# A change to a kernel

A Trainium2 kernel in raw Bass. Each change is traced through the code before it is run; then its result is given, and at the end why.

## The inputs

The reference program's inputs, by name, type and shape:

~~~text
dense_ctx: float32 [512, 16]
ids: int32 [512, 39]
tbl_0: float32 [1000, 16]
tbl_1: float32 [12500, 16]
tbl_2: float32 [1000, 16]
tbl_3: float32 [12500, 16]
tbl_4: float32 [12500, 16]
tbl_5: float32 [12500, 16]
tbl_6: float32 [125000, 16]
tbl_7: float32 [1250, 16]
tbl_8: float32 [125000, 16]
tbl_9: float32 [12500, 16]
tbl_10: float32 [1250, 16]
tbl_11: float32 [12500, 16]
tbl_12: float32 [125000, 16]
tbl_13: float32 [12500, 16]
tbl_14: float32 [1000, 16]
tbl_15: float32 [125000, 16]
tbl_16: float32 [125000, 16]
tbl_17: float32 [1000, 16]
tbl_18: float32 [1250, 16]
tbl_19: float32 [1250, 16]
tbl_20: float32 [125000, 16]
tbl_21: float32 [1000, 16]
tbl_22: float32 [125000, 16]
tbl_23: float32 [12500, 16]
tbl_24: float32 [125000, 16]
tbl_25: float32 [12500, 16]
tbl_26: float32 [1250, 16]
tbl_27: float32 [12500, 16]
tbl_28: float32 [12500, 16]
tbl_29: float32 [1000, 16]
tbl_30: float32 [1000, 16]
tbl_31: float32 [12500, 16]
tbl_32: float32 [125000, 16]
tbl_33: float32 [1000, 16]
tbl_34: float32 [1000, 16]
tbl_35: float32 [12500, 16]
tbl_36: float32 [1250, 16]
tbl_37: float32 [12500, 16]
tbl_38: float32 [125000, 16]
W_top1: float32 [272, 512]
b_top1: float32 [512]
W_top2: float32 [512, 256]
b_top2: float32 [256]
W_top3: float32 [256, 1]
L0_rec_W0: float32 [1521, 128]
L0_rec_W1: float32 [4992, 128]
~~~

## The kernel

This version passes the check below.

~~~python
from contextlib import ExitStack
import concourse.bass as bass
from concourse import mybir
F32 = mybir.dt.float32
F32R = mybir.dt.float32r
BF16 = mybir.dt.bfloat16
I32 = mybir.dt.int32
ALU = mybir.AluOpType
ACT = mybir.ActivationFunctionType
P = 128
B, NF, D, O = 512, 39, 16, 128
CTX, H1, H2 = 16, 512, 256
TILE = 128
TILES = B // TILE
ROTS = NF // 2 + 1
RPT = P // NF
KT = -(-ROTS // RPT)
KROWS = [NF * min(RPT, ROTS - RPT * k) for k in range(KT)]
R = NF * RPT
COLS = 512
GROUPS = TILE * D // COLS
GB = COLS // D
BB = P // D
SUB = GB // BB
MX = NF + 1
PRING = 4
AHEAD = 3
SELS = KT + 1
GS = TILES * GROUPS
M1, M2 = H1 // P, H2 // P
def posted(q):
    return q - 1 if q and q != GROUPS else None
def early(q):
    return q % GROUPS == GROUPS - 1 and GROUPS < q < GS - 1
def turns():
    out = [("parts", 0, 0), ("parts", 0, 1)]
    for q in range(GS):
        if posted(q) is not None:
            out.append(("e", q - 1, 0))
        if early(q):
            out += [("parts", (q + 1) // GROUPS, half) for half in range(2)]
        if posted(q) is not None:
            out += [("z", q - 1, j) for j in range(SUB)]
        if q == GROUPS - 1 or q == GS - 1:
            out += [("e", q, 0)] + [("z", q, j) for j in range(SUB)]
        if q == GROUPS - 1:
            out += [("parts", 1, 0), ("parts", 1, 1)]
    return out
def ahead(q):
    return GROUPS if q < GROUPS else GS
def cin_tower(nc, A, out):
    ctx = ExitStack()
    with ctx:
        def sb(name, shape, dt=F32):
            return ctx.enter_context(nc.sbuf_tensor(name, shape, dt))
        def sem(name):
            return ctx.enter_context(nc.semaphore(name))
        ident = sb("ident", [P, P])
        ident16 = sb("ident16", [P, P], BF16)
        sel = sb("sel", [R, SELS, R], BF16)
        sel_m = sb("sel_m", [R, NF], BF16)
        own = sb("own", [P, BB])
        w0 = sb("w0", [R, KT, O])
        w0_hi = sb("w0_hi", [R, KT, O], F32R)
        w0_lo = sb("w0_lo", [R, KT, O], F32R)
        w0_mirror = sb("w0_mirror", [R, KT, O])
        w1 = sb("w1", [P, NF, O])
        wt1 = sb("wt1", [P, 2, H1])
        wt1_ctx = sb("wt1_ctx", [CTX, H1])
        wt2 = sb("wt2", [P, M1, H2])
        wt3 = sb("wt3", [P, M2])
        b1 = sb("b1", [P, M1])
        b2 = sb("b2", [P, M2])
        ctx_t = sb("ctx_t", [CTX, B])
        ids = sb("ids", [P, TILES, NF], I32)
        emb = sb("emb", [P, TILES, NF * D])
        rest = sb("rest", [P, D, NF])
        parts = sb("parts", [P, D, R], BF16)
        parts_t = [sb(f"parts_t{p}", [R, TILE, D], BF16) for p in range(2)]
        z_sb = [sb(f"z_sb{p}", [P, MX, TILE]) for p in range(2)]
        r2_sb = sb("r2_sb", [P, TILE])
        h1_sb = sb("h1_sb", [P, M1, TILE])
        h2_sb = sb("h2_sb", [P, M2, TILE])
        y_sb = sb("y_sb", [1, B])
        left = [sb(f"left{p}", [R, COLS]) for p in range(2)]
        pairs = [sb(f"pairs{p}", [R, COLS]) for p in range(PRING)]
        pairs_hi = [sb(f"pairs_hi{p}", [R, COLS], F32R) for p in range(PRING)]
        pairs_lo = [sb(f"pairs_lo{p}", [R, COLS], F32R) for p in range(PRING)]
        x1t_sb = sb("x1t_sb", [P, COLS])
        x1_sb = sb("x1_sb", [P, SUB, O])
        diag = [sb(f"diag{p}", [P, SUB, BB, MX]) for p in range(2)]
        bank = [ctx.enter_context(nc.psum_tensor(f"bank{n}", [P, 512], F32)) for n in range(8)]
        ps_sel = bank[0:AHEAD]
        ps_x = bank[3:5]
        ps_mlp = bank[5]
        ps_turn = bank[6:8]
        turn_order = turns()
        def turn_bank(*entry):
            return ps_turn[turn_order.index(entry) % 2]
        s_ids = sem("s_ids")
        s_const = sem("s_const")
        s_w0 = sem("s_w0")
        s_w1 = sem("s_w1")
        s_wt = sem("s_wt")
        s_w0_sum = sem("s_w0_sum")
        s_w0_hi = sem("s_w0_hi")
        s_w0_parts = sem("s_w0_parts")
        s_ones = sem("s_ones")
        s_gather = [sem(f"s_gather{t}") for t in range(TILES)]
        s_hi = sem("s_hi")
        s_rest = sem("s_rest")
        s_mid = sem("s_mid")
        s_parts = sem("s_parts")
        s_pt = sem("s_pt")
        s_parts_t0 = sem("s_parts_t0")
        s_parts_t1 = sem("s_parts_t1")
        s_sel = sem("s_sel")
        s_left = sem("s_left")
        s_pairs = sem("s_pairs")
        s_pairs_hi = sem("s_pairs_hi")
        s_pairs_lo = sem("s_pairs_lo")
        s_l1 = sem("s_l1")
        s_x1t = sem("s_x1t")
        s_xt = sem("s_xt")
        s_x1 = sem("s_x1")
        s_m = sem("s_m")
        s_diag = sem("s_diag")
        s_z = sem("s_z")
        s_z_sb = sem("s_z_sb")
        s_r2 = sem("s_r2")
        s_r2_sb = sem("s_r2_sb")
        s_h1 = sem("s_h1")
        s_h1_sb = sem("s_h1_sb")
        s_h2 = sem("s_h2")
        s_h2_sb = sem("s_h2_sb")
        s_y = sem("s_y")
        s_y_sb = sem("s_y_sb")
        s_out = sem("s_out")
        block = ctx.enter_context(nc.Block())
        @block.sync
        def _(sp):
            sp.dma_start(ids[:, :, :], A["ids"].rearrange("(t p) f -> p t f", p=P)).then_inc(s_ids, 16)
            sp.dma_start(ident16[:, :], A["ident16"].bitcast(BF16)).then_inc(s_const, 16)
            sp.dma_start(ident[:, :], A["ident"]).then_inc(s_const, 16)
            sp.dma_start(sel[:, :, :], A["sel"].bitcast(BF16)).then_inc(s_const, 16)
            sp.dma_start(sel_m[:, :], A["sel_m"].bitcast(BF16)).then_inc(s_const, 16)
            sp.dma_start(own[:, :], A["own"]).then_inc(s_const, 16)
            sp.dma_start(w0[:, :, :], A["w0"]).then_inc(s_w0, 16)
            sp.dma_start(w0_mirror[:, :, :], A["w0_mirror"]).then_inc(s_w0, 16)
            sp.dma_start(w1[:, :, :], A["w1"]).then_inc(s_w1, 16)
            sp.dma_start(wt1[:, :, :], A["wt1"]).then_inc(s_wt, 16)
            sp.dma_start(wt1_ctx[:, :], A["wt1_ctx"]).then_inc(s_wt, 16)
            sp.dma_start(wt2[:, :, :], A["wt2"]).then_inc(s_wt, 16)
            sp.dma_start(wt3[:, :], A["wt3"]).then_inc(s_wt, 16)
            sp.dma_start(b1[:, :], A["b1"]).then_inc(s_wt, 16)
            sp.dma_start(b2[:, :], A["b2"]).then_inc(s_wt, 16)
            sp.dma_start(ctx_t[:, :], A["ctx_t"]).then_inc(s_wt, 16)
            sp.wait_ge(s_y_sb, TILES)
            sp.dma_start(out.rearrange("b o -> o b"), y_sb[:, :]).then_inc(s_out, 16)
            sp.wait_ge(s_out, 16)
        @block.gpsimd
        def _(pool):
            pool.wait_ge(s_ids, 16)
            for t in range(TILES):
                for f in range(NF):
                    nc.gpsimd.indirect_dma_start(
                        out=emb[:, t, f * D:(f + 1) * D], out_offset=None, in_=A[f"tbl_{f}"],
                        in_offset=bass.IndirectOffsetOnAxis(ap=ids[:, t, f:f + 1], axis=0),
                    ).then_inc(s_gather[t], 16)
        @block.scalar
        def _(act):
            def split_hi(t):
                act.wait_ge(s_gather[t], 16 * NF)
                if t:
                    act.wait_ge(s_pt, 2 * t)
                nc.scalar.copy(parts[:, :, 0:NF], emb[:, t, :].rearrange("b (m d) -> b d m", d=D)).then_inc(s_hi, 1)
            def split_mid(t):
                act.wait_ge(s_rest, t + 1)
                nc.scalar.copy(parts[:, :, NF:2 * NF], rest[:, :, :]).then_inc(s_mid, 1)
            def take_parts_t1(t):
                act.wait_ge(s_pt, 2 * t + 2)
                ps = turn_bank("parts", t, 1)[0:R, :].bitcast(BF16)
                nc.scalar.copy(parts_t[t % 2][:, :, D // 2:D].rearrange("r b d -> r d b"),
                               ps.rearrange("r (d b) -> r d b", b=TILE)).then_inc(s_parts_t1, 1)
            def take_left(q):
                act.wait_ge(s_sel, q * SELS + 1)
                if q >= 2:
                    act.wait_ge(s_pairs, (q - 1) * KT)
                nc.scalar.copy(left[q % 2][:, :], ps_sel[q * SELS % AHEAD][0:R, :]).then_inc(s_left, 1)
            def pair_hi(n):
                r = KROWS[n % KT]
                act.wait_ge(s_pairs, n + 1)
                if n >= PRING:
                    act.wait_ge(s_l1, n - PRING + 1)
                nc.scalar.copy(pairs_hi[n % PRING][0:r, :], pairs[n % PRING][0:r, :]).then_inc(s_pairs_hi, 1)
            def take_x1t(q):
                act.wait_ge(s_l1, (q + 1) * KT)
                nc.scalar.copy(x1t_sb[:, :], ps_x[q % 2][:, :]).then_inc(s_x1t, 1)
            def take_x1(q):
                act.wait_ge(s_xt, q + 1)
                nc.scalar.copy(x1_sb[:, :, :], ps_x[q % 2][:, :].rearrange("p (j o) -> p j o", j=SUB)).then_inc(s_x1, 1)
            def take_z(q, j):
                act.wait_ge(s_z, q * SUB + j + 1)
                t, g = divmod(q, GROUPS)
                b0 = g * GB + j * BB
                nc.scalar.copy(z_sb[t % 2][:, :, b0:b0 + BB].rearrange("n m b -> n b m"),
                               turn_bank("z", q, j)[:, 0:BB * MX].rearrange("n (b m) -> n b m", m=MX)).then_inc(s_z_sb, 1)
            def take_r2(t):
                act.wait_ge(s_r2, t + 1)
                nc.scalar.copy(r2_sb[:, :], ps_mlp[:, 0:TILE]).then_inc(s_r2_sb, 1)
            def take_h1(t):
                act.wait_ge(s_h1, t + 1)
                for m in range(M1):
                    last = nc.scalar.activation(h1_sb[:, m, :], ps_mlp[:, m * TILE:(m + 1) * TILE], ACT.Relu,
                                                bias=b1[:, m:m + 1])
                last.then_inc(s_h1_sb, 1)
            def take_h2(t):
                act.wait_ge(s_h2, t + 1)
                for m in range(M2):
                    last = nc.scalar.activation(h2_sb[:, m, :], ps_mlp[:, m * TILE:(m + 1) * TILE], ACT.Relu,
                                                bias=b2[:, m:m + 1])
                last.then_inc(s_h2_sb, 1)
            def take_y(t):
                act.wait_ge(s_y, t + 1)
                nc.scalar.copy(y_sb[:, t * TILE:(t + 1) * TILE], ps_mlp[0:1, 0:TILE]).then_inc(s_y_sb, 1)
            act.wait_ge(s_wt, 16 * 7)
            split_hi(0)
            split_mid(0)
            take_parts_t1(0)
            take_left(0)
            hi = 0
            for q in range(GS):
                for k in range(KT):
                    while hi < min(q * KT + k + AHEAD, ahead(q) * KT):
                        pair_hi(hi)
                        hi += 1
                    if posted(q) is not None:
                        if k == 0:
                            take_x1t(q - 1)
                        if k == 1:
                            take_x1(q - 1)
                        if k >= KT - SUB:
                            take_z(q - 1, k - (KT - SUB))
                    if early(q):
                        t = (q + 1) // GROUPS
                        if k == 0:
                            split_hi(t)
                        if k == 1:
                            split_mid(t)
                        if k == 3:
                            take_parts_t1(t)
                    if k == KT - AHEAD and q + 1 < ahead(q):
                        take_left(q + 1)
                    if q == GROUPS and k == 1:
                        take_h1(0)
                    if q == GROUPS and k == 4:
                        take_h2(0)
                    if q == GROUPS + 1 and k == 0:
                        take_y(0)
                    t, g = q // GROUPS - 1, q % GROUPS
                    if t >= 1:
                        if g == 2 and k == 6:
                            take_r2(t)
                        if g == 3 and k == 1:
                            take_h1(t)
                        if g == 3 and k == 4:
                            take_h2(t)
                        if g == 3 and k == 6:
                            take_y(t)
                if q in (GROUPS - 1, GS - 1):
                    take_x1t(q)
                    take_x1(q)
                    for j in range(SUB):
                        take_z(q, j)
                if q == GROUPS - 1:
                    split_hi(1)
                    split_mid(1)
                    take_r2(0)
                    take_parts_t1(1)
                    take_left(q + 1)
            take_r2(TILES - 1)
            take_h1(TILES - 1)
            take_h2(TILES - 1)
            take_y(TILES - 1)
        @block.vector
        def _(dve):
            def split_rest(t):
                dve.wait_ge(s_hi, t + 1)
                nc.vector.tensor_tensor(rest[:, :, :], emb[:, t, :].rearrange("b (m d) -> b d m", d=D),
                                        parts[:, :, 0:NF], ALU.subtract).then_inc(s_rest, 1)
            def split_lo(t):
                dve.wait_ge(s_mid, t + 1)
                dve.wait_ge(s_rest, t + 1)
                nc.vector.tensor_tensor(parts[:, :, 2 * NF:3 * NF], rest[:, :, :], parts[:, :, NF:2 * NF],
                                        ALU.subtract).then_inc(s_parts, 1)
            def take_parts_t0(t):
                dve.wait_ge(s_pt, 2 * t + 1)
                ps = turn_bank("parts", t, 0)[0:R, :].bitcast(BF16)
                nc.vector.tensor_copy(parts_t[t % 2][:, :, 0:D // 2].rearrange("r b d -> r d b"),
                                      ps.rearrange("r (d b) -> r d b", b=TILE)).then_inc(s_parts_t0, 1)
            def multiply(n):
                q, k = divmod(n, KT)
                r, s = KROWS[k], q * SELS + k + 1
                dve.wait_ge(s_sel, s + 1)
                if k == 0:
                    dve.wait_ge(s_left, q + 1)
                if n >= PRING:
                    dve.wait_ge(s_pairs_hi, n - PRING + 1)
                    dve.wait_ge(s_pairs_lo, n - PRING + 1)
                nc.vector.tensor_tensor(pairs[n % PRING][0:r, :], ps_sel[s % AHEAD][0:r, :],
                                        left[q % 2][0:r, :], ALU.mult).then_inc(s_pairs, 1)
            def pair_lo(n):
                r = KROWS[n % KT]
                dve.wait_ge(s_pairs_hi, n + 1)
                dve.wait_ge(s_pairs, n + 1)
                if n >= PRING:
                    dve.wait_ge(s_l1, n - PRING + 1)
                nc.vector.tensor_tensor(pairs_lo[n % PRING][0:r, :], pairs[n % PRING][0:r, :],
                                        pairs_hi[n % PRING][0:r, :].bitcast(F32), ALU.subtract).then_inc(s_pairs_lo, 1)
            def spread(q, j):
                if j == 0:
                    dve.wait_ge(s_m, q + 1)
                if q >= 2:
                    dve.wait_ge(s_z, (q - 2) * SUB + j + 1)
                e_m = turn_bank("e", q, 0)[:, j * NF:(j + 1) * NF].unsqueeze(1)
                nc.vector.tensor_tensor(diag[q % 2][:, j, :, 0:NF], e_m.to_broadcast([P, BB, NF]),
                                        own[:, :].unsqueeze(2).to_broadcast([P, BB, NF]),
                                        ALU.mult).then_inc(s_diag, 1)
            dve.wait_ge(s_const, 16 * 5)
            for p in range(2):
                nc.vector.tensor_copy(diag[p][:, :, :, NF:MX],
                                      own[:, :].unsqueeze(1).unsqueeze(3).to_broadcast([P, SUB, BB, 1]),
                                      ).then_inc(s_ones, 1)
            dve.wait_ge(s_w0, 16 * 2)
            nc.vector.tensor_tensor(w0[:, :, :], w0[:, :, :], w0_mirror[:, :, :], ALU.add).then_inc(s_w0_sum, 1)
            dve.wait_ge(s_w0_sum, 1)
            nc.vector.tensor_copy(w0_hi[:, :, :], w0[:, :, :]).then_inc(s_w0_hi, 1)
            dve.wait_ge(s_w0_hi, 1)
            nc.vector.tensor_tensor(w0_lo[:, :, :], w0[:, :, :], w0_hi[:, :, :].bitcast(F32),
                                    ALU.subtract).then_inc(s_w0_parts, 1)
            split_rest(0)
            split_lo(0)
            take_parts_t0(0)
            made = low = 0
            for q in range(GS):
                for k in range(KT):
                    while made < min(q * KT + k + AHEAD + 1, ahead(q) * KT):
                        multiply(made)
                        made += 1
                        if low < made - 1:
                            pair_lo(low)
                            low += 1
                    if made == ahead(q) * KT and low < made:
                        pair_lo(low)
                        low += 1
                    if posted(q) is not None and k < 2:
                        for j in range(SUB // 2):
                            spread(q - 1, k * (SUB // 2) + j)
                    if early(q):
                        t = (q + 1) // GROUPS
                        if k == 0:
                            split_rest(t)
                        if k == 1:
                            split_lo(t)
                        if k == 2:
                            take_parts_t0(t)
                if q in (GROUPS - 1, GS - 1):
                    for j in range(SUB):
                        spread(q, j)
                if q == GROUPS - 1:
                    split_rest(1)
                    split_lo(1)
                    take_parts_t0(1)
        @block.tensor
        def _(pe):
            def take_turn(*entry):
                e = turn_order.index(entry)
                if e >= 2:
                    kind, n, j = turn_order[e - 2]
                    if kind == "parts":
                        pe.wait_ge(s_parts_t1 if j else s_parts_t0, n + 1)
                    elif kind == "e":
                        pe.wait_ge(s_diag, (n + 1) * SUB)
                    else:
                        pe.wait_ge(s_z_sb, n * SUB + j + 1)
                return ps_turn[e % 2]
            def transpose_parts(t, half):
                if half == 0:
                    pe.wait_ge(s_parts, t + 1)
                ps = take_turn("parts", t, half)[0:R, :].bitcast(BF16)
                for d in range(D // 2):
                    last = nc.tensor.transpose(ps[:, d * TILE:(d + 1) * TILE],
                                               parts[:, half * (D // 2) + d, :], ident16[:, :])
                last.then_inc(s_pt, 1)
            def select(s):
                q, c = divmod(s, SELS)
                t, g = divmod(q, GROUPS)
                if c == 0 and g == 0:
                    pe.wait_ge(s_parts_t0, t + 1)
                    pe.wait_ge(s_parts_t1, t + 1)
                if s >= AHEAD:
                    q2, c2 = divmod(s - AHEAD, SELS)
                    if c2 == 0:
                        pe.wait_ge(s_left, q2 + 1)
                    else:
                        pe.wait_ge(s_pairs, q2 * KT + c2)
                rows = KROWS[c - 1] if c else R
                nc.tensor.matmul(ps_sel[s % AHEAD][0:rows, :], sel[:, c, 0:rows],
                                 parts_t[t % 2][:, g * GB:(g + 1) * GB, :].rearrange("r b d -> r (b d)"),
                                 start=True, stop=True).then_inc(s_sel, 1)
            def layer1(q, k):
                n, r = q * KT + k, KROWS[k]
                if k == 0 and q >= 2:
                    pe.wait_ge(s_x1, q - 1)
                hi, lo = pairs_hi[n % PRING][0:r, :], pairs_lo[n % PRING][0:r, :]
                pe.wait_ge(s_pairs_hi, n + 1)
                nc.tensor.matmul(ps_x[q % 2][:, :], w0_lo[0:r, k, :], hi, start=(k == 0), stop=False)
                nc.tensor.matmul(ps_x[q % 2][:, :], w0_hi[0:r, k, :], hi, start=False, stop=False)
                pe.wait_ge(s_pairs_lo, n + 1)
                nc.tensor.matmul(ps_x[q % 2][:, :], w0_hi[0:r, k, :], lo, start=False,
                                 stop=(k == KT - 1)).then_inc(s_l1, 1)
            def turn_x1(q):
                pe.wait_ge(s_x1t, q + 1)
                for j in range(SUB):
                    last = nc.tensor.transpose(ps_x[q % 2][:, j * O:(j + 1) * O], x1t_sb[:, j * P:(j + 1) * P],
                                               ident[:, :])
                last.then_inc(s_xt, 1)
            def turn_e(q):
                t, g = divmod(q, GROUPS)
                ps = take_turn("e", q, 0)
                for j in range(SUB):
                    b0 = g * GB + j * BB
                    last = nc.tensor.matmul(ps[:, j * NF:(j + 1) * NF],
                                            parts_t[t % 2][:, b0:b0 + BB, :].rearrange("r b d -> r (b d)"), sel_m[:, :],
                                            start=True, stop=True)
                last.then_inc(s_m, 1)
            def interact(q, j):
                if j == 0:
                    pe.wait_ge(s_x1, q + 1)
                pe.wait_ge(s_diag, q * SUB + j + 1)
                nc.tensor.matmul(take_turn("z", q, j)[:, 0:BB * MX], x1_sb[:, j, :],
                                 diag[q % 2][:, j, :, :].rearrange("p b m -> p (b m)"),
                                 start=True, stop=True).then_inc(s_z, 1)
            def layer2(t, m0, m1):
                if m0 == 0:
                    pe.wait_ge(s_z_sb, (t + 1) * (GROUPS * SUB))
                    if t:
                        pe.wait_ge(s_y_sb, t)
                for m in range(m0, m1):
                    last = nc.tensor.matmul(ps_mlp[:, 0:TILE], w1[:, m, :], z_sb[t % 2][:, m, :],
                                            start=(m == 0), stop=(m == NF - 1))
                if m1 == NF:
                    last.then_inc(s_r2, 1)
            def hidden1(t):
                pe.wait_ge(s_r2_sb, t + 1)
                for m in range(M1):
                    o, w = ps_mlp[:, m * TILE:(m + 1) * TILE], slice(m * P, (m + 1) * P)
                    nc.tensor.matmul(o, wt1[:, 0, w], z_sb[t % 2][:, NF, :], start=True, stop=False)
                    nc.tensor.matmul(o, wt1[:, 1, w], r2_sb[:, :], start=False, stop=False)
                    last = nc.tensor.matmul(o, wt1_ctx[:, w], ctx_t[:, t * TILE:(t + 1) * TILE],
                                            start=False, stop=True)
                last.then_inc(s_h1, 1)
            def hidden2(t):
                pe.wait_ge(s_h1_sb, t + 1)
                for m in range(M2):
                    for c in range(M1):
                        last = nc.tensor.matmul(ps_mlp[:, m * TILE:(m + 1) * TILE], wt2[:, c, m * P:(m + 1) * P],
                                                h1_sb[:, c, :], start=(c == 0), stop=(c == M1 - 1))
                last.then_inc(s_h2, 1)
            def output(t):
                pe.wait_ge(s_h2_sb, t + 1)
                for c in range(M2):
                    last = nc.tensor.matmul(ps_mlp[0:1, 0:TILE], wt3[:, c:c + 1], h2_sb[:, c, :],
                                            start=(c == 0), stop=(c == M2 - 1))
                last.then_inc(s_y, 1)
            pe.wait_ge(s_const, 16 * 5)
            pe.wait_ge(s_w0_parts, 1)
            pe.wait_ge(s_ones, 2)
            pe.wait_ge(s_w1, 16)
            pe.wait_ge(s_wt, 16 * 7)
            transpose_parts(0, 0)
            transpose_parts(0, 1)
            picked = 0
            for q in range(GS):
                if posted(q) is not None:
                    turn_e(q - 1)
                for k in range(KT):
                    while picked < min(q * SELS + k + 2 + AHEAD + (k > AHEAD), ahead(q) * SELS):
                        select(picked)
                        picked += 1
                    layer1(q, k)
                    if early(q) and 2 <= k <= 3:
                        transpose_parts((q + 1) // GROUPS, k - 2)
                    if posted(q) is not None:
                        if k == 1:
                            turn_x1(q - 1)
                        if k >= KT - SUB:
                            interact(q - 1, k - (KT - SUB))
                    if q == GROUPS and k == 3:
                        hidden2(0)
                    if q == GROUPS and k == 6:
                        output(0)
                    t, g = q // GROUPS - 1, q % GROUPS
                    if t >= 1:
                        if g in (1, 2):
                            m = ((g - 1) * KT + k) * 3
                            if m < NF:
                                layer2(t, m, min(m + 3, NF))
                        if g == 3 and k == 0:
                            hidden1(t)
                        if g == 3 and k == 3:
                            hidden2(t)
                        if g == 3 and k == 5:
                            output(t)
                if q in (GROUPS - 1, GS - 1):
                    turn_e(q)
                    turn_x1(q)
                    for j in range(SUB):
                        interact(q, j)
                    layer2(q // GROUPS, 0, NF)
                if q == GROUPS - 1:
                    transpose_parts(1, 0)
                    transpose_parts(1, 1)
                    hidden1(0)
            hidden1(TILES - 1)
            hidden2(TILES - 1)
            output(TILES - 1)
_TABLES = [f"tbl_{f}" for f in range(NF)]
def _laid_out(inputs):
    import numpy as np
    a = {name: np.ascontiguousarray(inputs[name]) for name in ["ids"] + _TABLES}
    c = {}
    w = np.asarray(inputs["L0_rec_W0"])
    w0 = np.zeros((KT * R, O), w.dtype)
    w0_mirror = np.zeros((KT * R, O), w.dtype)
    k, m = np.divmod(np.arange(ROTS * NF), NF)
    n = (m + k) % NF
    w0[:ROTS * NF] = w[m * NF + n]
    w0_mirror[NF:ROTS * NF] = w[(n * NF + m)[NF:]]
    a["w0"] = np.ascontiguousarray(w0.reshape(KT, R, O).transpose(1, 0, 2))
    a["w0_mirror"] = np.ascontiguousarray(w0_mirror.reshape(KT, R, O).transpose(1, 0, 2))
    a["w1"] = np.ascontiguousarray(np.asarray(inputs["L0_rec_W1"]).reshape(NF, O, O).transpose(1, 0, 2))
    wt1 = np.asarray(inputs["W_top1"])
    a["wt1"] = np.ascontiguousarray(wt1[:2 * O].reshape(2, P, H1).transpose(1, 0, 2))
    a["wt1_ctx"] = np.ascontiguousarray(wt1[2 * O:])
    a["wt2"] = np.ascontiguousarray(np.asarray(inputs["W_top2"]).reshape(M1, P, H2).transpose(1, 0, 2))
    a["wt3"] = np.ascontiguousarray(np.asarray(inputs["W_top3"]).reshape(M2, P).T)
    a["b1"] = np.ascontiguousarray(np.asarray(inputs["b_top1"]).reshape(M1, P).T)
    a["b2"] = np.ascontiguousarray(np.asarray(inputs["b_top2"]).reshape(M2, P).T)
    a["ctx_t"] = np.ascontiguousarray(np.asarray(inputs["dense_ctx"]).T)
    one = 0x3F80
    sel = np.zeros((R, SELS, R), np.uint16)
    for col in range(R):
        r, m = divmod(col, NF)
        for part in range(3):
            sel[part * NF + m, 0, col] = one
            for t in range(KT):
                sel[part * NF + (m + RPT * t + r) % NF, 1 + t, col] = one
    c["sel"] = sel
    sel_m = np.zeros((R, NF), np.uint16)
    for row in range(R):
        sel_m[row, row % NF] = one
    c["sel_m"] = sel_m
    own = np.zeros((P, BB), np.float32)
    own[np.arange(P), np.arange(P) // D] = 1
    c["own"] = own
    c["ident"] = np.eye(P, dtype=np.float32)
    c["ident16"] = np.eye(P, dtype=np.uint16) * one
    a.update(c)
    return a
def kernel(**inputs):
    import concourse.bacc as _bacc
    from concourse.bass_utils import run_bass_kernel_spmd as _run
    nc = _bacc.Bacc("TRN2", target_bir_lowering=False, num_devices=1)
    arrays, args = {}, {}
    for name, a in _laid_out(inputs).items():
        arrays[f"in_{name}"] = a
        args[name] = nc.dram_tensor(f"in_{name}", a.shape, mybir.dt.from_np(a.dtype), kind="ExternalInput").ap()
    y = nc.dram_tensor("out_y", (B, 1), F32, kind="ExternalOutput").ap()
    cin_tower(nc, args, y)
    return _run(nc, [arrays], core_ids=[0]).results[0]["out_y"]
~~~

## The check

Each version is built for the chip and then run in the instruction-level simulator with its race detector on. The run must end, and the outputs must be finite and agree with the reference within bounds. A version can fail by a data race, a semaphore race, a deadlock, NaN or inf, wrong values, a read of memory that it has not written, or a refusal by the build. The simulator fills memory that was never written with NaN and refuses most reads of bytes that still belong to an earlier tile. The race detector takes semaphore waits and drains, with what follows from them, as order. Queue order serves between TensorE's matmuls and transposes, except in the row-tile case below; on another engine it does not order a compute instruction's write after an earlier compute instruction's read, whatever the distance. It also counts as data races, when nothing orders them, two engines on one PSUM bank and 32-partition quadrant, reads included; two matmuls from different row tiles of one tiling mode into one bank and quadrant; and two Pool instructions in which different Q7 cores both read or both write the same 16 partitions, the cores being counted from each operand's start partition. A wait on an engine's compute instruction covers its earlier compute instructions. Most reads of SBUF or PSUM bytes last written under another tensor's name are refused, padding included.

## Change 1, to the kernel above

~~~diff
--- before.py
+++ after.py
@@ -234,6 +234,8 @@
                     while hi < min(q * KT + k + AHEAD, ahead(q) * KT):
                         pair_hi(hi)
                         hi += 1
+                    if k == AHEAD and q + 1 < ahead(q):
+                        take_left(q + 1)
                     if posted(q) is not None:
                         if k == 0:
                             take_x1t(q - 1)
@@ -249,8 +251,6 @@
                             split_mid(t)
                         if k == 3:
                             take_parts_t1(t)
-                    if k == KT - AHEAD and q + 1 < ahead(q):
-                        take_left(q + 1)
                     if q == GROUPS and k == 1:
                         take_h1(0)
                     if q == GROUPS and k == 4:
@@ -485,7 +485,7 @@
                 if posted(q) is not None:
                     turn_e(q - 1)
                 for k in range(KT):
-                    while picked < min(q * SELS + k + 2 + AHEAD + (k > AHEAD), ahead(q) * SELS):
+                    while picked < min(q * SELS + k + 2 + AHEAD + (k >= AHEAD), ahead(q) * SELS):
                         select(picked)
                         picked += 1
                     layer1(q, k)
~~~

### Trace

1. The diff, hunk by hunk.
 - ACT hunk 1: adds `take_left(q + 1)` at `k == AHEAD` (k=3), after the `pair_hi` loop and before the posted and early work. It touches `left`, `ps_sel`, `s_sel`, `s_pairs`, `s_left`.
 - ACT hunk 2: removes the same call at `k == KT - AHEAD` (k=4), which stood after the early work of that trip.
 - PE hunk: `(k > AHEAD)` becomes `(k >= AHEAD)`. Only the bound at k=3 changes. It touches `select`, `ps_sel`, `s_sel`.

2. Constants: ROTS=20, RPT=3, KT=7, SELS=8, GROUPS=4, GS=16, SUB=4. The old select bound at k=3 was 8q+8; the new one is 8q+9. So `select(8q+8)`, chunk c=0 of group q+1, moves from the k=4 trip to the k=3 trip, ahead of `layer1(q, 3)`. At k=4 the bound stays 8q+10, so only `select(8q+9)` is left there.

3. First trips, q=0. ACT at k=3 runs `pair_hi(5)` and then `take_left(1)`, which waits `s_sel` >= 9. PE at k=3 issues select 7 and select 8. Select 8 has `s - AHEAD` = 5, c2=5, and waits `s_pairs` >= 5, given by `multiply(4)`, which DVE issues in its k=1 trip. Does `multiply(4)` depend on the moved call? It needs `s_sel` >= 6, from select 5 at PE k=1, and `s_pairs_hi`, `s_pairs_lo` >= 1. `s_left` >= 1 was met earlier by `take_left(0)`. No cycle here.

4. Is the new write to `left` safe? `take_left(q+1)` writes `left[(q+1)%2]`, last read by the multiplies of group q-1. The wait `act.wait_ge(s_pairs, (q - 1) * KT)` with argument q+1 demands 7q, which covers them all. This closes on the wait, wherever the call stands.

5. Is the `ps_sel` bank free? For q=1, select 16 goes to bank 1, last held by select 13, whose reader is `multiply(11)`; the wait is `s_pairs` >= 1*7+5 = 12. That completion covers the read. ACT then reads bank 1 only after `s_sel` >= 17. No two engines meet in the bank.

6. Tile boundaries. At q=3 `ahead(3)` is 4, so selects are capped at 32 and `take_left(4)` is skipped in the loop; it comes after `take_parts_t1(1)`. Unchanged. At q=15 the cap is 128 and nothing new is issued.

7. Middle trip q=7. `early(7)` is true (7%4 = 3, 4 < 7 < 15), and `ahead(7)` is 16, so there is no cap. PE at k=3: bound is min(56+3+2+3+1, 128) = 65, so select 63 and select 64 are issued. For s=64: q=8, c=0, t=2, g=0, so the condition `c == 0 and g == 0` holds. Its waits are `pe.wait_ge(s_parts_t0, t + 1)` and `pe.wait_ge(s_parts_t1, t + 1)`, both with 3.

8. Who posts the third `s_parts_t1`? Only `take_parts_t1(2)` on ACT, at q=7, k=3. It first waits `s_pt` >= 2*2+2 = 6. The sixth `s_pt` comes from `transpose_parts(2, 1)`. PE issues that under `early(q) and 2 <= k <= 3` with k=3, after the select loop and after `layer1(7, 3)`. So select 64 waits in PE's own stream for something that follows a later PE instruction. Earlier calls give only `s_parts_t1` = 2 (tiles 0 and 1) and `s_pt` = 5 (two each for tiles 0 and 1, plus `transpose_parts(2, 0)` at k=2).

9. Could ACT get through by itself? No: `take_left(8)` at k=3 now stands before `take_parts_t1(2)` and waits `s_sel` >= 65, which only select 64 gives. That is a second closed cycle: ACT waits for select 64, and select 64 waits for `take_parts_t1(2)`, behind it on ACT. Before the change, select 64 came at k=4, after `transpose_parts(2, 1)`, and `take_left(8)` came after `take_parts_t1(2)`.

10. Does anything earlier fail? For q=1, 2, 4, 5 and 6 the chunk 8q+8 has g of 1 to 3, so the `parts` waits do not apply. For those with posted work, the call moves ahead of `take_z(q - 1, 0)`. Select 8q+8 does not wait for that `take_z`; it needs only `s_pairs`, and the interact of the same trip stands after it on PE. These groups go through.

11. Weighing: no race or stale read was found in `left` or `ps_sel`. The stop at q=7, k=3 holds on every schedule, because the missing increment lies behind the blocked wait in both the PE and ACT streams. DVE then starves and SP never sees `s_y_sb` reach 4. The forecast is a deadlock at select 64, before tile 2 begins.

Verdict before the run: it deadlocks (chance of passing: 2 in 100).

### Result

The version deadlocked.

~~~text
DeadlockException: Deadlock detected!
simulate(): machine quiescent with 5 timeline(s) still parked — deadlock:
  Core 0: PE waits for ACT, ACT waits for PE.
  Core 0: PE is stuck at I-2928 (EventSemaphore, just before kernel.py:408): s_parts_t1 (Sem119) is 2 and must be >= 3. ACT I-840 (TensorCopy, kernel.py:183) would add 1, but comes 3 instructions after I-835, where ACT is stuck; 1 more instruction would add to it.
  Core 0: ACT is stuck at I-835 (EventSemaphore, just before kernel.py:189): s_sel (Sem120) is 64 and must be >= 65. PE I-2929 (Matmult, kernel.py:408) would add 1, but comes 1 instruction after I-2928, where PE is stuck; 63 more instructions would add to it.
  Core 0: SP is stuck at I-69 (DMACopy, kernel.py:159): s_y_sb (Sem140) is 1 and must be >= 4. ACT I-1018 (TensorCopy, kernel.py:225) would add 1, but comes 112 instructions after I-835, where ACT is stuck; 2 more instructions would add to it.
  Core 0: PL is stuck at I-3826 (EventSemaphore, just after kernel.py:166): barrier_Pool_Activation_PE_DVE_SP_gather (Sem96) is 0 and must be >= 4. ACT I-3817 (Drain, just after kernel.py:225) would add 1, but comes 218 instructions after I-835, where ACT is stuck; 3 more instructions would add to it.
  Core 0: DVE is stuck at I-1719 (EventSemaphore, just before kernel.py:310): s_sel (Sem120) is 64 and must be >= 66. PE I-2929 (Matmult, kernel.py:408) would add 1, but comes 1 instruction after I-2928, where PE is stuck; 63 more instructions would add to it.
~~~

## Trying a fix

Steps 8 and 9 found it: PE waits at I-2928 for `s_parts_t1` >= 3, ACT at I-835 for `s_sel` >= 65. Where `early(q)` holds, select and `take_left` must follow `transpose_parts` and `take_parts_t1` at k=3; both moved lines need the exception, for q=11 too.

~~~diff
--- before.py
+++ after.py
@@ -235,5 +235,5 @@
                         pair_hi(hi)
                         hi += 1
-                    if k == AHEAD and q + 1 < ahead(q):
+                    if k == AHEAD + early(q) and q + 1 < ahead(q):
                         take_left(q + 1)
                     if posted(q) is not None:
@@ -486,5 +486,5 @@
                     turn_e(q - 1)
                 for k in range(KT):
-                    while picked < min(q * SELS + k + 2 + AHEAD + (k >= AHEAD), ahead(q) * SELS):
+                    while picked < min(q * SELS + k + 2 + AHEAD + (k >= AHEAD + early(q)), ahead(q) * SELS):
                         select(picked)
                         picked += 1
~~~

At q=7 and q=11 the next group's first select and `take_left` fall at k=4, behind the second half's transpose and copy at k=3. Other groups keep the k=3 place. The new order puts `take_left` ahead of `take_z(q - 1, 1)` at k=4, but that select waits only for parts and for `s_pairs`, already issued. Groups 8 to 15 have not run yet; their layer work waits for nothing behind the moved call, so the risk is small. Chance of passing: 95 in 100.

The patched version passed the check.

The pass confirms that all 16 groups run through with the exception at q=7 and q=11; the patched version was not run on a chip. It cures the fault and gives up the k=3 place in those two groups only, keeping it in twelve. The forecast's "waits for nothing behind the moved call" is false: at q=11 `output(1)` waits for `take_h2(1)`, behind `take_left(12)` on ACT. That output stands after select 96 on PE, so no cycle forms.

## Why change 1 failed

The deciding rule comes from the code: a wait cannot be met by an increment that sits behind it, directly or through another engine. Before the change, the trip at k=4 protected both lines, since `transpose_parts` and `take_parts_t1` had been issued one trip earlier. A chip would hang too: the Trainium skill's page on debugging hangs names unsatisfiable semaphore waits as a cause.

The trace in hindsight. The forecast of a deadlock was right. Steps 7, 8 and 9 decided it, and they hold. Step 10 lists only `take_z(q - 1, 0)` as overtaken. The old call at k=4 also stood after `pair_hi(7q+6)` and `take_z(q - 1, 1)`, an omission that alters nothing. The failing run settles that the trips before q=7 go through, and the pass of the patched version settles it for the moved call in the later groups outside early trips.

To carry over. When an issue bound or a call is moved one trip earlier in hand-ordered engine streams, list what the moved instruction waits for on each trip, with the extra waits that only some trips carry, here those of the first select of a tile prepared early. Check that no increment it needs sits behind it in its own stream, or behind a wait on another engine that depends on it.
